# A change to a kernel

A Trainium2 kernel in Tile. Each change is traced through the code before it is run; then its result is given, and at the end why.

## The inputs

The reference program's inputs, by name, type and shape:

~~~text
L0_attn_x: float32 [4, 1024, 256]
L0_attn_w_attn: float32 [768, 256]
L0_attn_w_proj: float32 [256, 256]
L0_ffn_gate_w: float32 [8, 256]
L0_ffn_gate_b: float32 [8]
L0_ffn_expert_bias: float32 [8]
L0_ffn_w1: float32 [8, 256, 1024]
L0_ffn_b1: float32 [8, 1024]
L0_ffn_w2: float32 [8, 1024, 256]
L0_ffn_b2: float32 [8, 256]
~~~

## The kernel

This version passes the check below. Parts that the changes do not touch are left out, as marked.

~~~python
from contextlib import ExitStack
import concourse.bass as bass
import concourse.tile as tile
from concourse import mybir
from concourse.masks import make_identity
from concourse._compat import with_exitstack
F32 = mybir.dt.float32
F16 = mybir.dt.float16
BF16 = mybir.dt.bfloat16
I32 = mybir.dt.int32
AF = mybir.ActivationFunctionType
ALU = mybir.AluOpType
AX = mybir.AxisListType
ET = mybir.EngineType
PSUM = bass.MemoryType.PSUM
DRAM = bass.MemoryType.DRAM
SX = 2.0 ** 11
SNUM = 2.0 ** -25
ONE = 2.0 ** 10
CAP = 6
SURE = 3
WQB = 2
GA = 4
GB = 2
TB2 = 2
TA = 2
PREP_GAP = 9
MAN = 0
LR = 80
NORM_ACT = (0, 1)
NPE = 32
LX = 8
AHEAD = 4
RB = 6
YB = 1
LOS = 2
LAG = (8, 20)
PK = 1
PL = 2
ND = 4
NE = 6
SHARE = 1.3
EPS_LN = 1e-5
EPS_DEN = 1e-6
BIG = 1.5 * 2.0 ** 30
PRODUCTS = ((0, 0), (0, 1), (1, 0))
@with_exitstack
def kernel_body(
    ctx: ExitStack,
    tc: tile.TileContext,
    x: bass.AP,
# ... lines 52 to 61 left out
):
    nc = tc.nc
    B, T, D = x.shape
    E, _, FF = w1.shape
    P = 128
    N = B * T
    NT = N // P
    TB = T // P
    KD = D // P
    KF = FF // P
    NP = D // 32
    BLK = 2 * P
    NJ = E * CAP
    xf = x.rearrange("b t d -> (b t) d")
    of = out.rearrange("b t d -> (b t) d")
    cp = ctx.enter_context(tc.tile_pool(name="const", bufs=1))
    dp = ctx.enter_context(tc.tile_pool(name="dram", bufs=1, space=DRAM))
    ps = ctx.enter_context(tc.tile_pool(name="ps", bufs=1, space=PSUM))
    def psum(name, dt=F32, tag="R"):
        return ps.tile([P, 512 if dt == F32 else 1024], dt, tag=tag, name=name, bufs={"R": RB, "Y": YB, "S": 1}[tag])
    xres = cp.tile([P, NT, D], F32, name="xres")
    def load_x(t0, t1):
        nc.sync.dma_start(xres[:, t0:t1, :], xf[t0 * P : t1 * P, :].rearrange("(t p) d -> p t d", p=P))
    idh = cp.tile([P, P], F16, name="idh")
    ones = cp.tile([P, P], F32, name="ones")
    nc.vector.memset(ones, 1.0)
    cmask = cp.tile([P, NP, 64], BF16, name="cmask")
    nc.vector.memset(cmask, SNUM)
    for h in range(2):
        nc.gpsimd.affine_select(
            cmask[64 * h : 64 * h + 64], cmask[64 * h : 64 * h + 64],
            [[0, NP], [1, 64]], ALU.is_ge, 0.0, base=0, channel_multiplier=-1,
        )
    smask = cp.tile([P, 2, NP, 17], BF16, name="smask")
    nc.vector.memset(smask, SNUM)
    nc.gpsimd.affine_select(
        smask, smask, [[0, 2], [-16, NP], [0, 17]], ALU.is_ge, 0.0, base=0, channel_multiplier=1
    )
    nc.gpsimd.affine_select(
        smask, smask, [[0, 2], [16, NP], [0, 17]], ALU.is_ge, 0.0, base=15, channel_multiplier=-1
    )
    mhalf = cp.tile([P, 8], F32, name="mhalf")
    nc.vector.memset(mhalf, -0.5)
    wqk = [cp.tile([P, KD, 3, 2, P], F16, name=f"wqkv{h}") for h in range(2)]
    wpj = [cp.tile([P, 2, D], F16, name=f"wpj{h}") for h in range(2)]
    wga = [cp.tile([P, KD, E], F16, name=f"wga{h}") for h in range(2)]
    scl = cp.tile([P, 8], F32, name="scl")
    cqk = cp.tile([P, 2], F32, name="cqk")
    sqk = cp.tile([P, 2], F32, name="sqk")
    cpj = cp.tile([P, 1], F32, name="cpj")
    cga = cp.tile([P, 1], F32, name="cga")
    epsd = cp.tile([P, 1], F32, name="epsd")
    gbt = cp.tile([P, E], F32, name="gbt")
    def pow2_root(p, v, tmp):
        nc.vector.tensor_scalar(tmp, v.bitcast(I32), 24, None, ALU.logical_shift_right)
        nc.vector.tensor_scalar(tmp, tmp, -1, 189, ALU.mult, ALU.add)
        nc.vector.tensor_scalar(p.bitcast(I32), tmp, 23, None, ALU.logical_shift_left)
    def weights_gen():
        wi = ep
        wall = wp.tile([P, WC], F32, name="wall", tag="wq", bufs=WQB).rearrange("p (c d) -> p c d", d=D)
        wr, wpr = wall[:, 0:6, :], wall[:, 6:8, :]
        load_x(0, 1)
        nc.sync.dma_start(wr[:, 0:4, :], w_attn[0 : 2 * D, :].rearrange("(c p) i -> p c i", p=P))
        load_x(1, 2)
        load_x(2, 4)
        nc.sync.dma_start(wr[:, 4:6, :], w_attn[2 * D :, :].rearrange("(c p) i -> p c i", p=P))
        nc.sync.dma_start(wpr, w_proj.rearrange("(c p) i -> p c i", p=P))
        for t in range(4, NT, 4):
            load_x(t, t + 4)
        rn = wi.tile([P, 9], F32, name="rn")
# ... lines 132 to 139 left out
        gb1 = wi.tile([P, E], F32, name="gb1")
        nc.gpsimd.dma_start(gb1, gate_b.rearrange("(o e) -> o e", o=1).to_broadcast((P, E)))
        nc.gpsimd.dma_start(gbt, expert_bias.rearrange("(o e) -> o e", o=1).to_broadcast((P, E)))
        yield
        for c in range(8):
            if c in (0, 1, 2, 3, 6):
                nc.scalar.activation(junk, wall[:, c, :], AF.Square, accum_out=rn[:, c : c + 1])
            else:
                nc.vector.scalar_tensor_tensor(
                    junkp, wall[:, c, :], 1.0, wall[:, c, :], ALU.mult, ALU.mult, accum_out=rn[:, c : c + 1]
# ... lines 150 to 152 left out
        rm = wi.tile([P, 5], F32, name="rm")
# ... lines 154 to 158 left out
        rd = wi.tile([5, 6], F32, name="rd")
        nc.vector.tensor_reduce(rd[:, 5:6], pr[:5, :P], AX.X, ALU.max)
        nc.vector.tensor_scalar(rd[:, 0:5], idf[:5, :5], rd[:, 5:6], None, ALU.mult)
        nc.tensor.matmul(pr[:, P : P + 5], ones[:5, :], rd[:, 0:5], start=True, stop=True)
        ra = wi.tile([P, 8], F32, name="ra")
        nc.vector.memset(ra[:, 7:8], 1.0)
        nc.vector.tensor_scalar(ra[:, 0:5], pr[:, P : P + 5], 0.5, 1e-30, ALU.mult, ALU.add)
        nc.vector.tensor_scalar(ra[:, 5:7], ra[:, 0:2], 512.0, 1.0, ALU.mult, ALU.add)
        pw = wi.tile([P, 8], F32, name="pw")
        pow2_root(pw, ra, wi.tile([P, 8], I32, name="pwi"))
        nc.vector.tensor_scalar(scl[:, 0:5], pw[:, 0:5], 2.0 ** 15, None, ALU.mult)
        yield
        def split(pt, shp, hi, lo, col):
            nc.scalar.activation(hi, shp(pt), AF.Copy, scale=scl[:, col : col + 1])
            for o in range(2):
                nc.vector.scalar_tensor_tensor(
                    lo[:, o], shp(pt)[:, o], scl[:, col : col + 1], hi[:, o], ALU.mult, ALU.subtract
                )
        for t3 in range(3):
            for k in range(KD):
# ... lines 179 to 181 left out
                split(
                    pt,
                    lambda a: a.rearrange("i (p o d) -> i o p d", o=2, d=16),
                    wqk[0][:, k, t3].rearrange("i o (p d) -> i o p d", d=16),
                    wqk[1][:, k, t3].rearrange("i o (p d) -> i o p d", d=16),
# ... lines 187 to 189 left out
            if t3 == 0:
                ci = wi.tile([P, 5], F32, name="ciw")
# ... lines 192 to 203 left out
        wg = wi.tile([P, KD * E], F32, name="wsg")
        nc.vector.tensor_scalar(wg, pt, scl[:, 4:5], None, ALU.mult)
        nc.vector.tensor_copy(wga[0].rearrange("p k e -> p (k e)"), wg)
        nc.vector.tensor_tensor(
            wga[1].rearrange("p k e -> p (k e)"), wg, wga[0].rearrange("p k e -> p (k e)"), ALU.subtract
        )
        yield
# ... lines 211 to 225 left out
    def on(t, f, *a):
        if 0 <= t < NT:
            f(t, *a)
    NR = 8
    xT = cp.tile([P, NR, 2 * KD, P], F16, name="xT")
    xn_d = dp.tile([N, 2 * D], F16, name="xn_d")
    lns = {}
    GROUPS = ((0, 2), (2, 4), (4, 8), (8, 16), (16, 24), (24, 32))
    group_of = {t: g for g, (a, b) in enumerate(GROUPS) for t in range(a, b)}
    def ln_stats(t):
# ... lines 236 to 238 left out
        if j == 0:
            lns[g] = dict(
                mv=lp.tile([P, n, 2], F32, name=f"mv{g}"), ve=lp.tile([P, n], F32, name=f"ve{g}"),
                rs=lp.tile([P, n], F32, name=f"rs{g}"),
            )
        d = lns[g]
        st = lp.tile([P, 6], F32, name="st", bufs=4)
        nc.vector.bn_stats(st, xres[:, t, :])
        nc.vector.bn_aggr(d["mv"][:, j, :], st)
        if t == b - 1:
            nc.vector.tensor_scalar(d["ve"], d["mv"][:, :, 1], EPS_LN, None, ALU.add)
            nc.gpsimd.tensor_tensor(d["rs"], d["ve"], mhalf[:, :n], ALU.pow)
    def ln_rstd(g):
        d = lns[g]
        q0 = lp.tile([P, 8], F32, name="q0", bufs=2)[:, : d["rs"].shape[1]]
        nc.vector.tensor_tensor(q0, d["rs"], d["rs"], ALU.mult)
        nc.vector.tensor_tensor(q0, q0, d["ve"], ALU.mult)
        nc.vector.tensor_scalar(q0, q0, -0.5 * SX, 1.5 * SX, ALU.mult, ALU.add)
        nc.vector.tensor_tensor(d["rs"], d["rs"], q0, ALU.mult)
    def ln_norm(t):
        d, j = lns[group_of[t]], t - GROUPS[group_of[t]][0]
        xs = lp.tile([P, D], F32, name="xs", bufs=3)
        nc.vector.tensor_scalar(xs, xres[:, t, :], d["mv"][:, j, 0:1], d["rs"][:, j : j + 1], ALU.subtract, ALU.mult)
        if t % 2 == 0:
            lns["xh", t // 2] = lp.tile([P, 2, 2, D], F16, name="xh", bufs=2)
        xh = lns["xh", t // 2][:, t % 2]
        nc.scalar.copy(xh[:, 0, :], xs)
        lns["xs", t] = xs
    def ln_lo(t):
        xs, xh = lns.pop(("xs", t)), lns["xh", t // 2]
        nc.gpsimd.tensor_tensor(xh[:, t % 2, 1, :], xs, xh[:, t % 2, 0, :], ALU.subtract)
        if t % 2 == 1:
            rows = slice((t - 1) * P, (t + 1) * P)
            nc.sync.dma_start(
                xn_d[rows, :].rearrange("(p t) d -> p (t d)", p=P), xh.rearrange("p t h d -> p (t h d)")
            )
    def ln_tr(t):
        xh = lns["xh", t // 2]
        if t % 2 == 0:
            lns["xT", t // 2] = (
                xT[:, t : t + 2] if t < NR else lp.tile([P, 2, 2 * KD, P], F16, name="xts", bufs=2)
# ... lines 280 to 288 left out
    def load_xT(t):
        r = t % NR
        nc.sync.dma_start_transpose(
            xT[:, r : r + 2].rearrange("p t c r -> p (t c) r"),
            xn_d[t * P : (t + 2) * P, :].rearrange("(p t) d -> p (t d)", p=P),
        )
    def gate_tiles(g):
        lg = psum(f"lg{g}")[:, : 2 * E].rearrange("p (t e) -> p t e", e=E)
        xt = lns.pop(("xT", g))
        for t in range(2):
            i = 0
            for hx, hw in PRODUCTS:
                for k in range(KD):
                    nc.tensor.matmul(lg[:, t, :], xt[:, t, 2 * hx + k, :], wga[hw][:, k, :], start=(i == 0), stop=(i == 5))
                    i += 1
        nc.vector.scalar_tensor_tensor(
            lgs[:, :, 2 * g : 2 * g + 2].rearrange("p e t -> p t e"), lg, cga, gbt.unsqueeze(1).to_broadcast((P, 2, E)), ALU.mult, ALU.add
        )
    gidx = cp.tile([P, NJ], I32, name="gidx")
    sidx = cp.tile([P, NJ], I32, name="sidx")
    cnt = cp.tile([P, E], I32, name="cnt")
    cntf = cp.tile([P, E], F32, name="cntf")
    fm = cp.tile([P, NT], F32, name="fm")
    rank = cp.tile([P, NT], F32, name="rank")
    RGROUPS = ((0, 12), (12, 24), (24, 32))
    rt = {}
    def iota(rp, name, shape, pattern, base=0, mult=0, dt=F32):
        t = rp.tile([P] + shape, dt, name=name)
        nc.gpsimd.iota(t, pattern, base=base, channel_multiplier=mult, allow_small_or_imprecise_dtypes=True)
        return t
    def route_setup(rp):
# ... lines 320 to 328 left out
        for i, (a, b) in enumerate(RGROUPS):
            later = rp.tile([P, E, b - a], F32, name=f"later{i}")
# ... lines 331 to 333 left out
    def route_group(rp, g):
# ... lines 335 to 337 left out
        def tmp(name, dt=F32):
            return rp.tile([P, RGROUPS[0][1]], dt, name=name)[:, :n]
# ... lines 340 to 343 left out
        eq = rp.tile([P, E, RGROUPS[0][1]], F32, name="eq")[:, :, :n]
# ... lines 345 to 348 left out
        oh = rp.tile([P, E * n], F16, name=f"oh{g}")
# ... lines 350 to 354 left out
        for _ in range(0 if last else LAG[0]):
# ... lines 356 to 359 left out
        cum = rp.tile([P, E * n], F32, name=f"cum{g}")
# ... lines 361 to 368 left out
        cur = rp.tile([P, E * n], F32, name=f"cur{g}")
# ... lines 370 to 382 left out
        CH = 4
# ... lines 384 to 399 left out
        for _ in range(0 if last else LAG[1]):
# ... lines 401 to 409 left out
        if not last:
            rt["pf"] = rp.tile([P, 2 * NJ], F16, name="pf")
# ... lines 412 to 414 left out
        pa = rp.tile([P, NJ], F32, name="pa")
# ... lines 416 to 420 left out
    def route_end(rp):
        pl = rt["place"].rearrange("p (e i) -> p e i", e=E)
        nc.vector.tensor_tensor(pl, pl, cntf.unsqueeze(2).to_broadcast((P, E, CAP)), ALU.is_ge)
        gf = rp.tile([P, NJ], F32, name="gf")
        nc.vector.tensor_copy(gf, gidx)
        nc.vector.scalar_tensor_tensor(sidx, rt["place"], 2.0 * N, gf, ALU.mult, ALU.add)
    WC = KD * FF
    WQ = WC // 2
    WA = WC + KF
    WB = WC + 1 + D
    wp = ctx.enter_context(tc.tile_pool(name="wts", bufs=1))
    wts = [[wp.tile([P, n], F32, name=f"w{m}_{i}") for m, n in enumerate((WA, WB))] for i in range(2)]
    b1t = wp.tile([P, E + 1, KF], F32, name="b1t")
    nsq = wp.tile([P, E + 1, 8], F32, name="nsq")
    prep = {}
    def bias_load():
        b1r = wts[1][0][: KF * E, :P]
        nc.scalar.dma_start(b1r, b1.rearrange("e (c f) -> (e c) f", f=P))
        return b1r
    def bias_tr(b1r):
        nc.vector.memset(nsq, 0.0)
        pb = psum("pb")[:, : E * KF]
        nc.tensor.transpose(pb, b1r, idf[: KF * E, : KF * E])
        nc.vector.tensor_copy(b1t[:, :E, :].rearrange("p e c -> p (e c)"), pb)
    def halves(e, m):
        wt = wts[e % 2][m]
        ws = wt[:, :WC].bitcast(F16)
        return ws[:, :WC], ws[:, WC:], wt[:, WC:]
    def expert_load(e, m):
        wq = wp.tile([P, WC], F32, name="wq", bufs=WQB)
        if m == 0:
            nc.sync.dma_start(wq.rearrange("p (k f) -> p k f", k=KD), w1[e].rearrange("(k p) f -> p k f", p=P))
        else:
            nc.sync.dma_start(wq.rearrange("p (k d) -> p k d", k=KF), w2[e].rearrange("(k p) d -> p k d", p=P))
        prep["wq", m] = wq
    def expert_norm(e, m, i):
        hi, _, _ = halves(e, m)
        if m == 0 and i == 0:
            nc.scalar.activation(hi[:, :KF], b1t[:, e, :], AF.Square, scale=0.125, accum_out=nsq[:, e, 4:5])
        q = prep["wq", m][:, i * WQ : (i + 1) * WQ]
        acc = nsq[:, e, 2 * m + i : 2 * m + i + 1]
        if m in NORM_ACT or e == 0:
            nc.scalar.activation(hi[:, :WQ], q, AF.Square, accum_out=acc)
        else:
            nc.vector.scalar_tensor_tensor(hi[:, :WQ], q, 1.0, q, ALU.mult, ALU.mult, accum_out=acc)
    def expert_total(e):
        n2 = nsq[:, e, 0:4].rearrange("p (m i) -> p m i", i=2)
        nc.vector.tensor_tensor(nsq[:, e, 4:5], nsq[:, e, 4:5], nsq[:, e, 0:1], ALU.add)
        nc.vector.tensor_copy(nsq[:, e, 5:6], nsq[:, e, 2:3])
        nc.vector.tensor_tensor(nsq[:, e, 4:6], nsq[:, e, 4:6], n2[:, :, 1], ALU.add)
        pn = psum(f"pn{e}")[:, 0:2]
        nc.tensor.matmul(pn, ones, nsq[:, e, 4:6], start=True, stop=True)
        prep["pn"] = pn
    def expert_scale(e):
        prep["sc"] = sc = wp.tile([P, 10], F32, name="sce", bufs=2)
        nc.vector.tensor_scalar(sc[:, 6:8], prep.pop("pn"), 0.5, 1e-30, ALU.mult, ALU.add)
        pow2_root(sc[:, 0:2], sc[:, 6:8], sc[:, 8:10].bitcast(I32))
        nc.vector.tensor_scalar(sc[:, 2:4], sc[:, 0:2], 2.0 ** 14, None, ALU.mult)
        nc.vector.tensor_scalar(halves(e, 0)[2][:, :KF], b1t[:, e, :], sc[:, 0:1], 2.0 ** 10, ALU.mult, ALU.mult)
        nc.vector.scalar_tensor_tensor(sc[:, 4:5], sc[:, 0:1], 2.0 ** 24, sc[:, 1:2], ALU.mult, ALU.mult)
        nc.vector.reciprocal(halves(e, 1)[2][:, 0:1], sc[:, 4:5])
    def expert_hi(e, m, i):
        hi, _, _ = halves(e, m)
        q = slice(i * WQ, (i + 1) * WQ)
        nc.scalar.activation(hi[:, q], prep["wq", m][:, q], AF.Copy, scale=prep["sc"][:, 2 + m : 3 + m])
    def expert_lo(e, m, i):
        hi, lo, _ = halves(e, m)
        q = slice(i * WQ, (i + 1) * WQ)
        for h in range(LOS):
            q = slice(i * WQ + h * (WQ // LOS), i * WQ + (h + 1) * (WQ // LOS))
            nc.vector.scalar_tensor_tensor(
                lo[:, q], prep["wq", m][:, q], prep["sc"][:, 2 + m : 3 + m], hi[:, q], ALU.mult, ALU.subtract
            )
    def prep_gen(e):
        if e >= E:
            return
        for m in range(2):
            for i in range(2):
                expert_norm(e, m, i)
                yield
        for _ in range(PREP_GAP):
            yield
        expert_total(e)
        nc.sync.dma_start(halves(e, 1)[2][:, 1 : 1 + D], b2[e : e + 1, :].to_broadcast((P, D)))
        yield
        yield
        expert_scale(e)
        last = None
        for m in range(2):
            for i in range(2):
                expert_hi(e, m, i)
                if last:
                    expert_lo(e, *last)
                last = (m, i)
                yield
        expert_lo(e, *last)
        if e + 1 < E:
            expert_load(e + 1, 0)
            expert_load(e + 1, 1)
        yield
    actx = ctx.enter_context(ExitStack())
    fp = actx.enter_context(tc.tile_pool(name="attf", bufs=2))
    hp = actx.enter_context(tc.tile_pool(name="atth", bufs=2))
    yp = actx.enter_context(tc.tile_pool(name="atty", bufs=2))
    one = actx.enter_context(tc.tile_pool(name="atto", bufs=1))
    NST = 2
    qst = [one.tile([96, NP, BLK], F16, name=f"qst{i}") for i in range(NST)]
    kst = [one.tile([96, 2, NP, BLK], F16, name=f"kst{i}") for i in range(NST)]
    NV = 4
    vfs = [[one.tile([P, 2 * 2 * NP * 17], F16, name=f"v{i}_{h}") for h in range(2)] for i in range(NV)]
    vts = [[v.rearrange("p (o q e) -> p o q e", o=2, e=17) for v in vs] for vs in vfs]
    def clear_gen():
        for i in range(NV):
            nc.gpsimd.memset(vfs[i][0].bitcast(F32), 0.0)
            nc.gpsimd.memset(vfs[i][1].bitcast(F32), 0.0)
            nc.gpsimd.memset(vts[i][0][0:64, 0, :, 16:17], ONE)
            nc.gpsimd.memset(vts[i][0][64:128, 1, :, 16:17], ONE)
            yield
            if i < NST:
                nc.gpsimd.memset(kst[i].bitcast(F32), 0.0)
                yield
    ectx = ctx.enter_context(ExitStack())
    ep = lp = ectx.enter_context(tc.tile_pool(name="early", bufs=1))
    lgs = ep.tile([P, E, NT], F32, name="lgs")
    idf = ep.tile([P, P], F32, name="idf")
    make_identity(nc, idf)
    nc.vector.tensor_copy(idh, idf)
    onesh = ep.tile([P, P], F16, name="onesh")
    nc.vector.memset(onesh, 1.0)
    trih = ep.tile([P, P], F16, name="trih")
    nc.vector.memset(trih, -1.0)
    nc.gpsimd.affine_select(trih, trih, [[-1, P]], ALU.is_ge, 0.0, base=0, channel_multiplier=1)
    SW = 2 * NP * 17
    SH = NP * 17
    dds, exs, hls, kts, ahs, snap, pys, yhs, yTs, pSs, scs, sfs, pvs, yfs = {}, {}, {}, {}, {}, {}, {}, {}, {}, {}, {}, {}, {}, {}
    def qk_pe(g, t3):
        if t3 == 0:
            hls[g] = hp.tile([P, 2, 2, 2, BLK], F16, name="hl", bufs=4)
        r = 2 * g % NR
        pq = psum(f"pq{g}_{t3}").rearrange("p (o t) -> p o t", o=2)
        for o in range(2):
            i = 0
            for hw, hx in PRODUCTS:
                for k in range(KD):
                    nc.tensor.matmul(
                        pq[:, o, :].rearrange("p (a t) -> p a t", t=P), wqk[hw][:, k, t3, o, :], xT[:, r : r + 2, 2 * hx + k, :],
                        start=(i == 0), stop=(i == 5),
                    )
                    i += 1
        col = slice(t3, t3 + 1)
        ex = fp.tile([P, 2, BLK], F32, name="ex")
        nc.scalar.activation(ex, pq, AF.Exp, scale=cqk[:, col])
        x1 = fp.tile([P, 2, BLK], F32, name="x1")
        nc.scalar.activation(x1, pq, AF.Identity, scale=cqk[:, col], bias=1.0)
        exs[g, t3] = (ex, x1)
    def qk_phi(g, t3):
        ex, x1 = exs[g, t3]
        nc.vector.scalar_tensor_tensor(ex, ex, 1.0, x1, ALU.min, ALU.max)
        nc.scalar.activation(hls[g][:, 0, :, t3, :], ex, AF.Copy, scale=sqk[:, t3 : t3 + 1])
    def qk_lo(g, t3):
        ex, _ = exs.pop((g, t3))
        hl = hls[g]
        nc.vector.scalar_tensor_tensor(
            hl[:, 1, :, t3, :], ex, sqk[:, t3 : t3 + 1], hl[:, 0, :, t3, :], ALU.mult, ALU.subtract
        )
        dd = dp.tile([2, 2, P, BLK], F16, name=f"qk_d{t3}", bufs=3)
        nc.sync.dma_start(dd.rearrange("h o r t -> r h o t"), hl[:, :, :, t3, :])
        dds[g, t3] = dd
    def stack_in(g, t3):
        dd = dds.pop((g, t3))
        dst = qst[g % NST] if t3 == 0 else kst[g % NST]
        for o in range(2):
            for j in range(3):
                rw = slice(48 * o + 16 * j, 48 * o + 16 * j + 16)
                h = ((0, 0, 1), (0, 1, 0))[t3][j]
                nc.sync.dma_start(
                    dst[rw] if t3 == 0 else dst[rw, o], dd[h, o].rearrange("(p d) t -> d p t", d=16)
                )
    def v_pe(t):
        vt = vts[t % NV]
        pv = psum(f"pv{t}")[:, : 2 * P].rearrange("p (c f) -> p c f", c=2)
        for c in range(2):
            cs = slice(64 * c, 64 * c + 64)
            for o in range(2):
                i = 0
                for hx, hw in PRODUCTS:
                    for k in range(KD):
                        nc.tensor.matmul(
                            pv[64 * o : 64 * o + 64, c, :], xT[:, t % NR, 2 * hx + k, cs], wqk[hw][:, k, 2, o, :],
                            start=(i == 0), stop=(i == 5),
                        )
                        i += 1
        pvs[t] = []
        for o in range(2):
            rw = slice(64 * o, 64 * o + 64)
            pvo = pv[rw].rearrange("p c (q e) -> p (c q) e", e=16)
            nc.scalar.mul(vt[0][rw, o, :, 0:16], pvo, 2.0 ** -15)
            pvs[t].append(pvo)
    def v_lo(t):
        vt = vts[t % NV]
        for o, pvo in enumerate(pvs.pop(t)):
            rw = slice(64 * o, 64 * o + 64)
            nc.vector.scalar_tensor_tensor(
                vt[1][rw, o, :, 0:16], pvo, 2.0 ** -15, vt[0][rw, o, :, 0:16], ALU.mult, ALU.subtract
            )
    def ktr_part(t):
        hl, tl = hls[t // 2], t % 2
        pk = psum(f"pk{t}", F16)[:, : 4 * P].rearrange("p (h c f) -> p h c f", h=2, c=2)
        for h in range(2):
            for c in range(2):
                for o in range(2):
                    nc.tensor.transpose(
                        pk[64 * o : 64 * o + 64, h, c, :],
                        hl[:, h, o, 1, tl * P + 64 * c : tl * P + 64 * c + 64], idh,
                    )
        kts[t] = yp.tile([P, 2, 2, P], F16, name="kt", bufs=3)
        nc.scalar.copy(kts[t], pk)
    def score_part(t, c):
        g, tl = t // 2, t % 2
        qs, ks = qst[g % NST], kst[g % NST]
        lt = slice(tl * P + 64 * c, tl * P + 64 * c + 64)
        pc = psum(f"pc{t}_{c}").rearrange("p (q t) -> p q t", q=NP)
        for q in range(NP):
            for o in range(2):
                nc.tensor.matmul(pc[64 * o : 64 * o + 64, q, :], ks[:, o, q, lt], qs[:, q, lt], start=True, stop=True)
        sc = fp.tile([P, NP, 64], F32, name="sc", bufs=2)
        nc.vector.tensor_tensor(sc, pc, cmask, ALU.mult)
        scs[t, c] = sc
    def score_split(t, c):
        sc = scs.pop((t, c))
        ah = hp.tile([P, NP, 64], F16, name="ah", bufs=4)
        al = hp.tile([P, NP, 64], F16, name="al", bufs=4)
        nc.scalar.copy(ah, sc)
        nc.gpsimd.tensor_tensor(al, sc, ah, ALU.subtract)
        ahs[t, c] = (ah, al)
    def state_part(t, c):
        ch = 2 * (t % TB) + c
        if ch == 2 * TB - 1:
            return
        if ch == 0:
            pSs[0] = psum(f"pS{t}", tag="S")[:, :SW]
        pS, kt, vt = pSs[0], kts[t], vts[t % NV]
        for i, (hk, hv) in enumerate(PRODUCTS):
            nc.tensor.matmul(
                pS.rearrange("p (o f) -> p o f", o=2), kt[:, hk, c, :],
                vt[hv][:, :, c * NP : (c + 1) * NP, :].rearrange("p o q e -> p o (q e)"),
                start=(ch == 0 and i == 0), stop=(i == 2), skip_group_check=(ch > 0),
            )
        sf = yp.tile([P, SW], F32, name="sf")
        nc.vector.tensor_tensor(sf, pS, smask.rearrange("p o q e -> p (o q e)"), ALU.mult)
        sfs[t, c] = sf
    def state_split(t, c):
        if (t, c) not in sfs:
            return
        sf = sfs.pop((t, c))
        sh = [yp.tile([P, SW], F16, name=f"sh{h}", bufs=4) for h in range(2)]
        nc.scalar.copy(sh[0], sf)
        nc.gpsimd.tensor_tensor(sh[1], sf, sh[0], ALU.subtract)
        snap[t, c] = sh
    def y_part(t, c):
# ... lines 681 to 684 left out
        py, hl, vt = pys[t], hls[g], vts[t % NV]
        lt = slice(tl * P + 64 * c, tl * P + 64 * c + 64)
        rw = slice(64 * c, 64 * c + 64)
        first = True
        if ch > 0:
            sh = snap.pop((t, 0) if c == 1 else (t - 1, 1))
            for o in range(2):
                for hq, hs in PRODUCTS:
# ... lines 693 to 696 left out
                    first = False
        aa = ahs.pop((t, c))
        for q in range(NP):
            for i, (ha, hv) in enumerate(PRODUCTS):
                nc.tensor.matmul(
                    py[rw, :, q, :], aa[ha][:, q, :], vt[hv][:, :, c * NP + q, :],
                    start=first, stop=(q == NP - 1 and i == 2),
                )
                first = False
        if c == 0:
            return
        pyf = pys.pop(t).rearrange("p o q e -> p (o q) e")
        dn = yp.tile([P, 2 * NP], F32, name="dn")
        nc.vector.tensor_scalar(dn, pyf[:, :, 16], epsd, 1.0 / ONE, ALU.add, ALU.mult)
        nc.vector.reciprocal(dn, dn)
        yf = yp.tile([P, 2 * NP, 16], F32, name="yf")
        nc.vector.tensor_tensor(yf, pyf[:, :, 0:16], dn.unsqueeze(2).to_broadcast((P, 2 * NP, 16)), ALU.mult)
        yh = yp.tile([P, 2, D], F16, name="yh")
        yff = yf.rearrange("p q e -> p (q e)")
        nc.gpsimd.tensor_scalar(yh[:, 0, :], yff, 1.0, 0.0, ALU.mult, ALU.add)
        yhs[t] = (yh, yff)
    def y_lo(t):
        yh, yff = yhs[t]
        nc.vector.tensor_tensor(yh[:, 1, :], yff, yh[:, 0, :], ALU.subtract)
    def ytr_part(t):
        yh, _ = yhs.pop(t)
        pt = psum(f"pyt{t}", F16)[:, : 4 * P].rearrange("p (c t) -> p c t", c=4)
        for c in range(4):
            nc.tensor.transpose(pt[:, c, :], yh[:, c // 2, (c % 2) * P : (c % 2 + 1) * P], idh)
        yTs[t] = yp.tile([P, 4, P], F16, name="yT")
        nc.scalar.copy(yTs[t], pt)
    def proj_part(t):
        yT = yTs.pop(t)
        po = psum(f"po{t}")[:, :D]
        i = 0
        for hy, hw in PRODUCTS:
            for o in range(2):
                nc.tensor.matmul(po, yT[:, 2 * hy + o, :], wpj[hw][:, o, :], start=(i == 0), stop=(i == 5))
                i += 1
        nc.vector.scalar_tensor_tensor(xres[:, t, :], po, cpj, xres[:, t, :], ALU.mult, ALU.add)
    def take(gen, n):
        for _ in range(n):
            if next(gen, "done") == "done":
                return False
        return True
    yt_d = dp.tile([N, D], F32, name="yt_d")
    NYO = 3
    scatters = []
    slot = {}
    def gather_tile(j, rows=None):
        if j % 2 == 0:
            slot[j // 2, "xg"] = tp.tile([P, 2, 2 * D], F16, name="xg", bufs=GB)
        nc.gpsimd.indirect_dma_start(
            out=slot[j // 2, "xg"][:, j % 2, :], out_offset=None, in_=xn_d[:, :],
            in_offset=bass.IndirectOffsetOnAxis(ap=gidx[:, j : j + 1] if rows is None else rows, axis=0),
        )
    def transpose_tiles(j, n=2):
        xg = slot.pop((j // 2, "xg"))
        xgt = tp.tile([P, 2, 4, P], F16, name="xgt", bufs=TB2)
        nc.sync.dma_start_transpose(
            xgt[:, :n].rearrange("p t c r -> p (t c) r"), xg[:, :n, :].rearrange("p t d -> p (t d)")
        )
        for i in range(n):
            slot[j + i, "xT"] = xgt[:, i]
    def w1_part(j, p):
        xgt = slot[j, "xT"]
        hi, lo, bs = halves(j // CAP, 0)
        w = [h.rearrange("p (k f) -> p k f", k=KD) for h in (hi, lo)]
        ph = psum(f"ph{j}_{p}")[:, : 2 * P].rearrange("p (c t) -> p c t", c=2)
        for c in range(2):
            fs = slice((2 * p + c) * P, (2 * p + c + 1) * P)
            i = 0
            for hw, hx in PRODUCTS:
                for k in range(KD):
                    nc.tensor.matmul(ph[:, c, :], w[hw][:, k, fs], xgt[:, 2 * hx + k, :], start=(i == 0), stop=(i == 5))
                    i += 1
        hf = tp.tile([P, 2, P], F32, name="hf", bufs=2)
        for c in range(2):
            nc.scalar.activation(
                hf[:, c, :], ph[:, c, :], AF.Relu, bias=bs[:, 2 * p + c : 2 * p + c + 1], scale=2.0 ** -15
            )
        slot[j, "hf", p] = hf
    def h_split(j, p):
        hf = slot.pop((j, "hf", p))
        if p == 0:
            slot[j, "hs"] = [tp.tile([P, KF, P], F16, name=f"hs{h}", bufs=2) for h in range(2)]
        hs = slot[j, "hs"]
        cs = slice(2 * p, 2 * p + 2)
        nc.vector.tensor_copy(hs[0][:, cs, :], hf)
        nc.vector.tensor_tensor(hs[1][:, cs, :], hf, hs[0][:, cs, :], ALU.subtract)
    def w2_part(j, p):
        hi, lo, extra = halves(j // CAP, 1)
        w = [h.rearrange("p (k d) -> p k d", k=KF) for h in (hi, lo)]
        hs = slot[j, "hs"]
        if p == 0:
            slot[j, "py"] = psum(f"pye{j}")[:, :D]
        py = slot[j, "py"]
        for c in (2 * p, 2 * p + 1):
            for i, (hh, hw) in enumerate(PRODUCTS):
                nc.tensor.matmul(
                    py, hs[hh][:, c, :], w[hw][:, c, :], start=(c == 0 and i == 0), stop=(c == KF - 1 and i == 2)
                )
        if p == KF // 2 - 1:
            slot.pop((j, "py"))
            slot.pop((j, "hs"))
            slot.pop((j, "xT"))
            nc.vector.scalar_tensor_tensor(yos[j % NYO], py, extra[:, 0:1], extra[:, 1 : 1 + D], ALU.mult, ALU.add)
    def scatter_tile(j):
        ins = nc.gpsimd.indirect_dma_start(
            out=yt_d[:, :], out_offset=bass.IndirectOffsetOnAxis(ap=sidx[:, j : j + 1], axis=0), in_=yos[j % NYO],
            in_offset=None, bounds_check=N - 1, oob_is_err=False,
        )
        for s in scatters:
            tc.declare_no_dep(ins.ins, s.ins, reason="the slots scatter to distinct rows")
        scatters.append(ins)
    NW = KF // 2
    def slot_items(j):
        def first():
            if j + GA < NJ:
                gather_tile(j + GA)
            if j % 2 == 0 and j + TA < NJ:
                transpose_tiles(j + TA)
        def w1(p):
            w1_part(j, p)
            if p > 0:
                h_split(j, p - 1)
        def w2(p):
            if p == 0:
                h_split(j, NW - 1)
            w2_part(j, p)
        def w1_w2():
            for p in range(NW):
                w1(p)
            for p in range(NW):
                w2(p)
        e, i = j // CAP, j % CAP
        if i == 0:
            slot["ne"] = nc.values_load(
                cnt[0:1, e : e + 1], engines=(ET.PE, ET.Activation, ET.DVE), min_val=0, max_val=N
            )
        yield 0.3, first
        if i < SURE:
            for p in range(NW):
                yield 0.65, lambda: w1(p)
            for p in range(NW):
                yield 0.65, lambda: w2(p)
        else:
            def arm():
                with tc.If(slot["ne"] > i * P):
                    w1_w2()
            yield (4.5, 2.5, 1.5)[i - SURE], arm
        yield 0, lambda: scatter_tile(j)
    def overflow():
        NO = NT - CAP
        tab_d = dp.tile([NO * P, 1], I32, name="tab_d")
        ovx_d = dp.tile([NO, 1], I32, name="ovx_d")
        b1_d = dp.tile([E, P, KF], F32, name="b1_d")
        mi = wp.tile([P, 2], I32, name="mi")
        mf = wp.tile([P, 1], F32, name="mf")
        nc.vector.tensor_reduce(mf, cntf, AX.X, ALU.max)
        nc.vector.tensor_copy(mi[:, 0:1], mf)
        most = nc.values_load(mi[0:1, 0:1], min_val=0, max_val=N)
        with tc.If(most > CAP * P):
            xw = wp.tile([P, WC], F32, name="xw", tag="wq", bufs=WQB)
            at = [0]
            def tmp(n, dt=F32):
                t = xw[:, at[0] : at[0] + n]
                at[0] += n
                return t if dt == F32 else t.bitcast(dt)
            oi = tmp(E, I32)
            ns, inc, exc, one1 = tmp(E), tmp(E), tmp(E), tmp(E)
            nc.vector.tensor_scalar(ns, cntf, float(-CAP * P), 0.0, ALU.add, ALU.max)
            nc.vector.tensor_scalar(oi, ns, P - 1.0, None, ALU.add)
            nc.vector.tensor_scalar(oi, oi, 7, None, ALU.logical_shift_right)
# ... lines 871 to 873 left out
            nc.vector.tensor_tensor(exc, inc, ns, ALU.subtract)
            pos, hit = tmp(NT), tmp(NT)
            posi, tok = tmp(NT, I32), tmp(NT, I32)
            nc.vector.tensor_scalar(hit, rank, CAP * P - 0.5, float(2 * N), ALU.is_lt, ALU.mult)
            nc.vector.scalar_tensor_tensor(pos, rank, float(-CAP * P), hit, ALU.add, ALU.add)
            for e in range(E):
                nc.vector.tensor_scalar(hit, fm, float(E - e), exc[:, e : e + 1], ALU.is_equal, ALU.mult)
                nc.vector.scalar_tensor_tensor(pos, hit, float(P), pos, ALU.mult, ALU.add)
            nc.vector.tensor_copy(posi, pos)
            nc.gpsimd.iota(tok, [[2 * P, NT // 2], [1, 2]], base=0, channel_multiplier=2)
            none, kk, xe, xh = tmp(NO, I32), tmp(NO), tmp(NO), tmp(NO)
            nc.gpsimd.iota(none, [[0, NO]], base=N, channel_multiplier=0)
            nc.sync.dma_start(tab_d.rearrange("(k p) o -> p (k o)", p=P), none)
            nc.gpsimd.iota(kk, [[1, NO]], base=0, channel_multiplier=0, allow_small_or_imprecise_dtypes=True)
            nc.vector.memset(xe, 0.0)
            for e in range(E - 1):
# ... lines 890 to 892 left out
            nc.vector.tensor_copy(xi, xe)
            nc.sync.dma_start(ovx_d.rearrange("k o -> o k"), xi[0:1, :])
            nc.sync.dma_start(b1_d.rearrange("e p c -> p e c"), b1t[:, :E, :])
            for t in range(NT):
                nc.gpsimd.indirect_dma_start(
                    out=tab_d[:, :], out_offset=bass.IndirectOffsetOnAxis(ap=posi[:, t : t + 1], axis=0),
                    in_=tok[:, t : t + 1], in_offset=None, bounds_check=NO * P - 1, oob_is_err=False,
                )
            ids = wp.tile([P, 2], I32, name="ids")
            with tc.For_i(0, NO, 1) as k:
                nc.sync.dma_start(mi[0:1, 1:2], ovx_d[bass.ds(k, 1), :])
                ex = nc.values_load(mi[0:1, 1:2], engines=(ET.SP,), min_val=0, max_val=E - 1)
                nc.sync.dma_start(ids[:, 0:1], tab_d[bass.ds(k * P, P), :])
                nc.vector.tensor_scalar(ids[:, 1:2], ids[:, 0:1], N - 1, None, ALU.min)
                nc.sync.dma_start(b1t[:, E, :], b1_d[bass.ds(ex, 1)].rearrange("e p c -> p (e c)"))
                nc.sync.dma_start(halves(E, 1)[2][:, 1 : 1 + D], b2[bass.ds(ex, 1), :].to_broadcast((P, D)))
                nc.vector.memset(nsq[:, E, :], 0.0)
                for m in range(2):
                    wq = wp.tile([P, WC], F32, name="wqx", tag="wq", bufs=WQB)
                    if m == 0:
                        nc.sync.dma_start(
                            wq.rearrange("p (k f) -> p k f", k=KD),
                            w1[bass.ds(ex, 1)].rearrange("e (k p) f -> p (e k) f", p=P),
                        )
                    else:
                        nc.sync.dma_start(
                            wq.rearrange("p (k d) -> p k d", k=KF),
                            w2[bass.ds(ex, 1)].rearrange("e (k p) d -> p (e k) d", p=P),
                        )
                    prep["wq", m] = wq
                    for i in range(2):
                        expert_norm(E, m, i)
                expert_total(E)
                expert_scale(E)
                for m in range(2):
                    for i in range(2):
                        expert_hi(E, m, i)
                        expert_lo(E, m, i)
                j = E * CAP
                gather_tile(j, ids[:, 1:2])
                transpose_tiles(j, 1)
                for p in range(NW):
                    w1_part(j, p)
                    h_split(j, p)
                for p in range(NW):
                    w2_part(j, p)
                nc.gpsimd.indirect_dma_start(
                    out=yt_d[:, :], out_offset=bass.IndirectOffsetOnAxis(ap=ids[:, 0:1], axis=0), in_=yos[j % NYO],
                    in_offset=None, bounds_check=N - 1, oob_is_err=False,
                )
    def attn_items(n):
        qg, qt = (n + 5) // 2, (n + 5) % 2
        has_q = qg < NT // 2
        yield 0.4, lambda: on(n + 1, score_part, 0)
        yield 0.9, lambda: on(n + 2, v_pe)
        yield 0.3, lambda: on(n + 2, ktr_part)
        if n + LX >= NR and (n + LX) % 2 == 0:
            yield 0, lambda: on(n + LX, load_xT)
        yield 0, lambda: on(n + 1, score_split, 0)
        yield 0.3, lambda: on(n - 1, ytr_part)
        yield 0, lambda: on(n + 2, v_lo)
        yield 0.7, lambda: on(n, y_part, 0)
        yield 0.3, lambda: on(n + 1, state_part, 0)
        if has_q:
            yield 1.3, lambda: qk_pe(qg, qt)
        yield 0, lambda: on(n + 1, state_split, 0)
        yield 0.6, lambda: on(n - 1, proj_part)
        yield 0.4, lambda: on(n + 1, score_part, 1)
        if has_q:
            yield 0, lambda: qk_phi(qg, qt)
        yield 0.7, lambda: on(n, y_part, 1)
        yield 0, lambda: on(n + 1, score_split, 1)
        if 0 <= n + 4 < NT:
            yield 0, lambda: stack_in((n + 4) // 2, (n + 4) % 2)
        yield 0.3, lambda: on(n + 1, state_part, 1)
        if has_q:
            yield 0, lambda: qk_lo(qg, qt)
        yield 0, lambda: on(n, y_lo)
        yield 0, lambda: on(n + 1, state_split, 1)
    def mix(a, b, share):
        ca = cb = 0.0
        for cost, f in a:
            f()
            ca += cost
            while cb < share * ca:
                got = next(b, None)
                if got is None:
                    break
                got[1]()
                cb += got[0]
    def ln_ticks(p0):
        stats = 2 * p0
        for k in range(p0, NT // 2 + 3):
            while stats < min(NT, 2 * (k + AHEAD)):
                ln_stats(stats)
                stats += 1
            if 2 * k < NT:
                g = group_of[2 * k]
                if GROUPS[g][0] == 2 * k:
                    ln_rstd(g)
                ln_norm(2 * k)
                yield
                ln_norm(2 * k + 1)
                yield
                ln_lo(2 * k)
                ln_lo(2 * k + 1)
                yield
            on(2 * k - 2, ln_tr)
            on(2 * k - 1, ln_tr)
            yield
            g = k - 2
            if 0 <= g < NT // 2:
                gate_tiles(g)
                lns["gated"] = 2 * g + 2
                yield
    def route_gen():
        for i, (_, b) in enumerate(RGROUPS):
            while lns.get("gated", 0) < b:
                yield
            yield from route_group(ep, i)
        route_end(ep)
        yield
    def step(gen, upto, state):
        while state[0] < upto and next(gen, "end") != "end":
            state[0] += 1
    if True:
        wg, cg = weights_gen(), clear_gen()
        next(wg)
        b1r = bias_load()
        expert_load(0, 0)
        ln_stats(0)
        ln_stats(1)
        next(wg)
        ln_stats(2)
        ln_stats(3)
        next(wg)
        ln_rstd(0)
        for t in (0, 1):
            ln_norm(t)
        for t in (0, 1):
            ln_lo(t)
        take(wg, 2)
        for t in (0, 1):
            ln_tr(t)
        take(wg, 3)
        ln_rstd(1)
        for t in (2, 3):
            ln_norm(t)
        for t in (2, 3):
            ln_lo(t)
        take(cg, 20)
        for t in (2, 3):
            ln_tr(t)
        route_setup(ep)
        lng, rg = ln_ticks(2), route_gen()
        pg = prep_gen(0)
        lc, pc, wc = [0], [0], [0]
        for n in range(-5, -5 + NE):
            items = list(attn_items(n))
            for i, (c, f) in enumerate(items):
                f()
                k = n + 5 + (i + 1) / len(items)
                step(wg, 20 * k, wc)
                last = lc[0]
                step(lng, LR * k / ND, lc)
                take(rg, max(lc[0] - last, 2))
                if k > PK and "b1" not in prep:
                    prep["b1"] = bias_tr(b1r)
                    expert_load(0, 1)
                step(pg, 20 * (k - PK) / PL, pc)
        for _ in pg:
            pass
        while take(lng, 1):
            take(rg, 2)
        for _ in rg:
            pass
        ectx.close()
        tp = ctx.enter_context(tc.tile_pool(name="et", bufs=2))
        yos = [tp.tile([P, D], F32, name=f"yo{i}", bufs=1) for i in range(NYO)]
        for y in yos:
            nc.vector.memset(y, 0.0)
        for j in range(GA):
            gather_tile(j)
            if j % 2 == 1 and j < TA:
                transpose_tiles(j - 1)
        def slots():
            for e in range(E):
                pg = prep_gen(e + 1)
                for j in range(e * CAP, (e + 1) * CAP):
                    for got in slot_items(j):
                        yield got
                        yield 0, lambda: next(pg, None)
                for _ in pg:
                    pass
            yield 0, overflow
        sg = slots()
        for n in range(-5 + NE, NT + 2):
            mix(attn_items(n), sg, SHARE)
        for _, f in sg:
            f()
        for c in range(NT // 2):
            if c % 4 == 0:
                yw = wp.tile([P, WC], F32, name="yw", tag="wq", bufs=WQB).rearrange("p (t d) -> p t d", d=D)
            ya = yw[:, 2 * (c % 4) : 2 * (c % 4) + 2, :]
            rows = slice(c * 2 * P, (c + 1) * 2 * P)
            nc.sync.dma_start(ya, yt_d[rows, :].rearrange("(p t) d -> p t d", p=P))
            nc.vector.tensor_tensor(ya, ya, xres[:, 2 * c : 2 * c + 2, :], ALU.add)
            nc.scalar.dma_start(of[rows, :].rearrange("(t p) d -> p t d", p=P), ya)
_INS = [
    "L0_attn_x", "L0_attn_w_attn", "L0_attn_w_proj", "L0_ffn_gate_w", "L0_ffn_gate_b",
    "L0_ffn_expert_bias", "L0_ffn_w1", "L0_ffn_b1", "L0_ffn_w2", "L0_ffn_b2",
]
_OUTS = [((4, 1024, 256), "float32")]
def kernel(**inputs):
    import numpy as _np
    import concourse.bacc as _bacc
    import concourse.tile as _tile
    from concourse import mybir as _mybir
    from concourse.bass_utils import run_bass_kernel_spmd as _run
    nc = _bacc.Bacc("TRN2", target_bir_lowering=False, num_devices=1)
    arrays, args = {}, []
    for name in _INS:
        a = _np.ascontiguousarray(inputs[name])
        arrays[f"in_{name}_dram"] = a
        args.append(nc.dram_tensor(f"in_{name}_dram", a.shape, _mybir.dt.from_np(a.dtype), kind="ExternalInput").ap())
    for i, (shape, dtype) in enumerate(_OUTS):
        dt = _mybir.dt.from_np(_np.dtype(dtype))
        args.append(nc.dram_tensor(f"out_{i}_dram", shape, dt, kind="ExternalOutput").ap())
    with _tile.TileContext(nc) as tc:
        kernel_body(tc, *args)
    r = _run(nc, [arrays], core_ids=[0])
    got = tuple(r.results[0][f"out_{i}_dram"] for i in range(len(_OUTS)))
    return got[0]
~~~

## The check

Each version is built for the chip and then run in the instruction-level simulator with its race detector on. The run must end, and the outputs must be finite and agree with the reference within bounds. A version can fail by a data race, a semaphore race, a deadlock, NaN or inf, wrong values, a read of memory that it has not written, or a refusal by the build. The simulator fills memory that was never written with NaN and refuses most reads of bytes that still belong to an earlier tile. Tile gives a tile its slot at its first write; tiles of one tag take their slots in the order in which the code first writes them, while other ready work may be reordered; a deadlock over slots is found when the kernel is built.

## Change 1, to the kernel above

~~~diff
--- before.py
+++ after.py
@@ -31,6 +31,8 @@
 NPE = 32
 LX = 8
 AHEAD = 4
+NPOOL = 7
+L0 = 0
 RB = 6
 YB = 1
 LOS = 2
@@ -713,7 +715,7 @@
         nc.vector.tensor_tensor(yf, pyf[:, :, 0:16], dn.unsqueeze(2).to_broadcast((P, 2 * NP, 16)), ALU.mult)
         yh = yp.tile([P, 2, D], F16, name="yh")
         yff = yf.rearrange("p q e -> p (q e)")
-        nc.gpsimd.tensor_scalar(yh[:, 0, :], yff, 1.0, 0.0, ALU.mult, ALU.add)
+        nc.scalar.copy(yh[:, 0, :], yff)
         yhs[t] = (yh, yff)
     def y_lo(t):
         yh, yff = yhs[t]
@@ -743,21 +745,23 @@
     NYO = 3
     scatters = []
     slot = {}
+    def new_xg(j):
+        slot[j // 2, "xg"] = xgs[j // 2 % GB]
+    def new_xgt(j):
+        xgt = tp.tile([P, 2, 4, P], F16, name="xgt", bufs=TB2)
+        slot[j // 2, "xgt"] = xgt
+        for i in range(2):
+            slot[j + i, "xT"] = xgt[:, i]
     def gather_tile(j, rows=None):
-        if j % 2 == 0:
-            slot[j // 2, "xg"] = tp.tile([P, 2, 2 * D], F16, name="xg", bufs=GB)
         nc.gpsimd.indirect_dma_start(
             out=slot[j // 2, "xg"][:, j % 2, :], out_offset=None, in_=xn_d[:, :],
             in_offset=bass.IndirectOffsetOnAxis(ap=gidx[:, j : j + 1] if rows is None else rows, axis=0),
         )
     def transpose_tiles(j, n=2):
-        xg = slot.pop((j // 2, "xg"))
-        xgt = tp.tile([P, 2, 4, P], F16, name="xgt", bufs=TB2)
+        xg, xgt = slot.pop((j // 2, "xg")), slot.pop((j // 2, "xgt"))
         nc.sync.dma_start_transpose(
             xgt[:, :n].rearrange("p t c r -> p (t c) r"), xg[:, :n, :].rearrange("p t d -> p (t d)")
         )
-        for i in range(n):
-            slot[j + i, "xT"] = xgt[:, i]
     def w1_part(j, p):
         xgt = slot[j, "xT"]
         hi, lo, bs = halves(j // CAP, 0)
@@ -810,12 +814,28 @@
             tc.declare_no_dep(ins.ins, s.ins, reason="the slots scatter to distinct rows")
         scatters.append(ins)
     NW = KF // 2
+    def load_count(e):
+        slot["n", e] = nc.values_load(
+            cnt[0:1, e : e + 1], engines=(ET.PE, ET.Activation, ET.DVE, ET.Pool, ET.SP), min_val=0, max_val=N
+        )
+    def taken(j):
+        e, i = j // CAP, j % CAP
+        return tc.If(slot["n", e] > i * P) if i >= SURE else ExitStack()
+    def gather_slot(j):
+        if j % 2 == 0:
+            new_xg(j)
+        with taken(j):
+            gather_tile(j)
+    def transpose_slots(j):
+        new_xgt(j)
+        with taken(j):
+            transpose_tiles(j)
     def slot_items(j):
         def first():
             if j + GA < NJ:
-                gather_tile(j + GA)
+                gather_slot(j + GA)
             if j % 2 == 0 and j + TA < NJ:
-                transpose_tiles(j + TA)
+                transpose_slots(j + TA)
         def w1(p):
             w1_part(j, p)
             if p > 0:
@@ -830,22 +850,21 @@
             for p in range(NW):
                 w2(p)
         e, i = j // CAP, j % CAP
-        if i == 0:
-            slot["ne"] = nc.values_load(
-                cnt[0:1, e : e + 1], engines=(ET.PE, ET.Activation, ET.DVE), min_val=0, max_val=N
-            )
+        if i == 0 and e + 1 < E:
+            load_count(e + 1)
         yield 0.3, first
         if i < SURE:
             for p in range(NW):
                 yield 0.65, lambda: w1(p)
             for p in range(NW):
                 yield 0.65, lambda: w2(p)
+            yield 0, lambda: scatter_tile(j)
         else:
             def arm():
-                with tc.If(slot["ne"] > i * P):
+                with taken(j):
                     w1_w2()
+                    scatter_tile(j)
             yield (4.5, 2.5, 1.5)[i - SURE], arm
-        yield 0, lambda: scatter_tile(j)
     def overflow():
         NO = NT - CAP
         tab_d = dp.tile([NO * P, 1], I32, name="tab_d")
@@ -929,6 +948,8 @@
                         expert_hi(E, m, i)
                         expert_lo(E, m, i)
                 j = E * CAP
+                new_xg(j)
+                new_xgt(j)
                 gather_tile(j, ids[:, 1:2])
                 transpose_tiles(j, 1)
                 for p in range(NW):
@@ -1047,6 +1068,10 @@
         lng, rg = ln_ticks(2), route_gen()
         pg = prep_gen(0)
         lc, pc, wc = [0], [0], [0]
+        while lc[0] < L0:
+            step(lng, lc[0] + 2, lc)
+            take(wg, 3)
+            take(rg, 2)
         for n in range(-5, -5 + NE):
             items = list(attn_items(n))
             for i, (c, f) in enumerate(items):
@@ -1054,7 +1079,7 @@
                 k = n + 5 + (i + 1) / len(items)
                 step(wg, 20 * k, wc)
                 last = lc[0]
-                step(lng, LR * k / ND, lc)
+                step(lng, L0 + (LR - L0) * k / ND, lc)
                 take(rg, max(lc[0] - last, 2))
                 if k > PK and "b1" not in prep:
                     prep["b1"] = bias_tr(b1r)
@@ -1068,13 +1093,17 @@
             pass
         ectx.close()
         tp = ctx.enter_context(tc.tile_pool(name="et", bufs=2))
+        xgs = [tp.tile([P, 2, 2 * D], F16, name=f"xg{i}", bufs=1) for i in range(GB)]
+        for xg in xgs:
+            nc.vector.memset(xg[:, 1], 0.0)
         yos = [tp.tile([P, D], F32, name=f"yo{i}", bufs=1) for i in range(NYO)]
         for y in yos:
             nc.vector.memset(y, 0.0)
+        load_count(0)
         for j in range(GA):
-            gather_tile(j)
+            gather_slot(j)
             if j % 2 == 1 and j < TA:
-                transpose_tiles(j - 1)
+                transpose_slots(j - 1)
         def slots():
             for e in range(E):
                 pg = prep_gen(e + 1)
@@ -1085,19 +1114,46 @@
                 for _ in pg:
                     pass
             yield 0, overflow
-        sg = slots()
+            yield 0, lambda: slot.update(end=True)
+        FT = 4
+        def sums():
+            ys, todo = [], list(range(NT // FT))
+            for c in range(NT // FT):
+                while todo and len(ys) < 2 * WC // (FT * D):
+                    i = todo.pop(0)
+                    if i % (WC // (FT * D)) == 0:
+                        yw = wp.tile([P, WC], F32, name="yw", tag="wq", bufs=WQB)
+                    k = i % (WC // (FT * D)) * FT * D
+                    ya = yw[:, k : k + FT * D]
+                    for h in range(FT // 2):
+                        rows = slice((i * FT + 2 * h) * P, (i * FT + 2 * h + 2) * P)
+                        nc.sync.dma_start(
+                            ya[:, 2 * h * D : (2 * h + 2) * D], yt_d[rows, :].rearrange("(p t) d -> p (t d)", p=P)
+                        )
+                    ys.append(ya)
+                    yield
+                while done[0] < (c + 1) * FT:
+                    yield
+                ya = ys.pop(0).rearrange("p (t d) -> p t d", d=D)
+                eng = nc.gpsimd if c < NPOOL else nc.vector
+                for h in range(FT // 2):
+                    t = c * FT + 2 * h
+                    eng.tensor_tensor(ya[:, 2 * h : 2 * h + 2], ya[:, 2 * h : 2 * h + 2], xres[:, t : t + 2, :], ALU.add)
+                    (nc.gpsimd if c < NPOOL else nc.sync).dma_start(
+                        of[t * P : (t + 2) * P, :].rearrange("(t p) d -> p t d", p=P), ya[:, 2 * h : 2 * h + 2]
+                    )
+                    yield
+        sg, fg, done = slots(), sums(), [0]
         for n in range(-5 + NE, NT + 2):
             mix(attn_items(n), sg, SHARE)
+            done[0] = n
+            if slot.get("end"):
+                take(fg, 6)
         for _, f in sg:
             f()
-        for c in range(NT // 2):
-            if c % 4 == 0:
-                yw = wp.tile([P, WC], F32, name="yw", tag="wq", bufs=WQB).rearrange("p (t d) -> p t d", d=D)
-            ya = yw[:, 2 * (c % 4) : 2 * (c % 4) + 2, :]
-            rows = slice(c * 2 * P, (c + 1) * 2 * P)
-            nc.sync.dma_start(ya, yt_d[rows, :].rearrange("(p t) d -> p t d", p=P))
-            nc.vector.tensor_tensor(ya, ya, xres[:, 2 * c : 2 * c + 2, :], ALU.add)
-            nc.scalar.dma_start(of[rows, :].rearrange("(t p) d -> p t d", p=P), ya)
+        done[0] = NT
+        for _ in fg:
+            pass
 _INS = [
     "L0_attn_x", "L0_attn_w_attn", "L0_attn_w_proj", "L0_ffn_gate_w", "L0_ffn_gate_b",
     "L0_ffn_expert_bias", "L0_ffn_w1", "L0_ffn_b1", "L0_ffn_w2", "L0_ffn_b2",
~~~

### Trace

1. Hunks in order.
- Constants `NPOOL = 7`, `L0 = 0`.
- `y_part`: `yh[:, 0, :]` moves from Pool to ScalarE.
- `new_xg`/`new_xgt`: xg becomes an index into two fixed tiles `xgs`; xgt (tag "xgt", `bufs=TB2`) is created outside `transpose_tiles`.
- `load_count`, `taken`, `gather_slot`, `transpose_slots`: counts go to five engines, and gathers and transposes of slots i >= 3 sit under `tc.If`.
- `slot_items`: the count is loaded one expert ahead; the scatter of i >= 3 moves into the If.
- `overflow`: calls `new_xg(j)`, `new_xgt(j)` for j = 48.
- Warm-up `while lc[0] < L0`, and a new step target.
- Setup: `xgs`, memsets of `xg[:, 1]`, `load_count(0)`.
- Tail: `sums()` replaces the final loop, on tag "wq" (two slots), yt_d, xres and `of`, and it can interleave with late attention.

2. `nc.scalar.copy(yh[:, 0, :], yff)`: yff is [128, 256] fp32 in SBUF and the output is F16 in SBUF, legal for ScalarE. `y_lo` reads `yh[:, 0, :]` on VectorE afterwards, and Tile orders it. Multiplying by 1.0 and adding 0.0 gave the same values.

3. Warm-up. With L0 = 0 the while never runs, and `L0 + (LR - L0) * k / ND` is `LR * k / ND`. No effect.

4. Do the xg indices hold? Pair q uses `xgs[q % 2]`. Setup gathers j = 0..3 into pairs 0 and 1 (xgs[0], xgs[1]) and transposes pair 0 after j = 1. Slot 0 gathers 4 into xgs[0] half 0, after the pair 0 transpose, and transposes pair 1. Slot 1 gathers 5. Slot 2 gathers 6 into xgs[1], already transposed, then transposes pair 2. Middle, slot 16: gathers 20 (pair 10), transposes pair 9, filled at slots 14 and 15. Last: j = 44 transposes pair 23 (46 < 48); gathers stopped after j = 43. Each `slot.pop` meets an entry made by its even gather or by `new_xgt`. The order of reuse is correct in code, and Tile tracks WAR on these fixed tiles.

5. Can a transpose read unwritten bytes? Pairs hold i = (0,1), (2,3), (4,5), since CAP = 6 is even. The pair of i = 2 is transposed unconditionally, while i = 3 may not be gathered. Half 1 was zeroed by `nc.vector.memset(xg[:, 1], 0.0)`, or holds an older gather of the same persistent tile. Half 0 of that pair is always gathered. For i = 4, the transpose and the half 0 gather share `n > 512`; half 1 is gathered under `n > 640` or holds earlier contents. The memset closes this.

6. Is an unfilled xgt half consumed? Slot i = 3 reads `xgt[:, 1]` only in `with taken(j)`, under the condition of its gather. Slot i = 5 needs n > 640, which implies the i = 4 transpose ran. Slot i = 4 has the identical condition. Skipped slots read nothing.

7. xgt slots: at j = 2 the tile of pair 2 needs the slot of pair 0. Pair 0's readers are w1 of j = 0 and 1, both earlier in code; so even when its first write is inside an If unit, nothing later has to run for it. For j = 4, pair 3 replaces pair 1, whose readers j = 2 and 3 precede. No cycle.

8. Are counts there in time? `load_count(0)` comes before the first gathers, and gather 3 (i = 3) uses ("n", 0). `slot_items(6e)` loads e+1 before its first yield; the next expert's i = 3 is first asked for at i = 5 of e. For e = 7 nothing further is loaded, and `j + GA < NJ` stops the gathers. The engine tuple covers Pool (gather, scatter), SP (transpose), PE, ACT and DVE (the arm). cnt belongs to `cp` and is filled in routing, whose generator is drained before; its lines are partly left out. The eight entries stay in the dictionary; eight scalars per engine at most is a modest register need, though the limit is not stated.

9. Does skipping scatters lose rows? A slot with n <= i*128 holds no token, and `route_end` adds 2N to sidx for places >= the count, so its scatter wrote nothing in bounds. Full and partial slots are still scattered. A skipped slot leaves yos alone; slot j+3 overwrites the tile, with tracked WAR. In the arm, `scatter_tile(j)` follows `w2` of the last p, which writes `yos[j % NYO]` on VectorE; Tile orders that inside the block. `declare_no_dep` removes edges only between scatters to distinct rows.

10. DMAs inside an If that is not taken: would later waiters hang? Tile generates the semaphores, and overflow in the passing code already has scatters and plain DMAs inside an If, followed by unconditional yt_d reads. This is supported use, though the new Ifs are many more.

11. Transposes: all are issued from SP, `load_xT` included, so they are one stream; the Trainium skill's warning on DMA transposes concerns different streams. Placing some in an If does not change the issuing engine.

12. Overflow: j = 48 gives pair 24, xgs[0], half 0. `gather_tile(j, ids...)` writes it, `transpose_tiles(j, 1)` reads only `xg[:, :1]`, and w1 reads `xgt[:, 0]`. Both new_ calls precede their uses. `w2_part` pops its keys.

13. `sums()` sizes. wall is viewed as eight chunks of D = 256, so WC = 2048, and `FT * D` = 1024: two items per yw, `len(ys) < 4`. c = 0 loads i = 0..3 into yw1 and yw2. c = 1 holds three, so it loads i = 4 with a third yw while i = 1 in yw1 is still unread in code. Does that deadlock over two slots? The i = 4 DMA waits for yw1's release, which waits for i = 1's add and output DMA. Those are Pool work needing only the i = 1 data and xres, and neither depends on i = 4. The first write of yw3 is held while other ready work is scheduled, so yw1 is released. c = 2 loads i = 5 into yw3; c = 3 loads i = 6 in yw4 and needs i = 3's work, of the same shape; c = 4 loads 7. No cycle arises, only a stall.

14. Rows and order. Item i, half h reads rows (4i+2h)*128 onward as "(p t)", the same pairing as the old c = 2i+h, adds xres tiles 4c+2h and +1, and stores with "(t p)" as before. `done[0] = n` follows `mix` of n, whose `proj_part` handled n-1; `done >= 4(c+1)` means tiles up to 4c+3 are final. For c = 7, n = 32 handled tile 31. Reads of yt_d begin only after `slot.update(end=True)`, which follows overflow and all scatters.

15. Engines: c = 0..6 use fp32 SBUF tensor_tensor on Pool, legal, with stores from Pool; c = 7 uses VectorE and SP. Tile orders each store after its add, and no PSUM is touched. SBUF: xgs match the two former xg slots, and yw reuses "wq".

16. Weighing: no certain fault was found. The riskiest access is yw3's first write before yw1's last reader in code; it closes because the i = 1 add and store depend on nothing later. Next is the half-filled xg, closed by the memset. Remaining doubt is builder behaviour for many Ifs containing DMAs. The forecast is that it passes.

Verdict before the run: it passes the check (chance of passing: 77 in 100).

### Result

The version passed the check.

## Why change 1 passed

A near version read memory that it had not written, or went out of bounds:

~~~text
RuntimeError: Attempt to read data for sbuf tensor xg_3163 (id: 378) accessed memory that's potentially conflicting with
  - xg_2363 (line 749, id: 315)
~~~

From that version to this one:

~~~diff
--- before.py
+++ after.py
@@ -747,5 +747,5 @@
     slot = {}
     def new_xg(j):
-        slot[j // 2, "xg"] = tp.tile([P, 2, 2 * D], F16, name="xg", bufs=GB)
+        slot[j // 2, "xg"] = xgs[j // 2 % GB]
     def new_xgt(j):
         xgt = tp.tile([P, 2, 4, P], F16, name="xgt", bufs=TB2)
@@ -1094,4 +1094,7 @@
         ectx.close()
         tp = ctx.enter_context(tc.tile_pool(name="et", bufs=2))
+        xgs = [tp.tile([P, 2, 2 * D], F16, name=f"xg{i}", bufs=1) for i in range(GB)]
+        for xg in xgs:
+            nc.vector.memset(xg[:, 1], 0.0)
         yos = [tp.tile([P, D], F32, name=f"yo{i}", bufs=1) for i in range(NYO)]
         for y in yos:
~~~

It holds because each `xg` buffer is now one lasting tile with every byte written before the first whole-pair read. The weak place is the pair of slots i = 2 and i = 3: `transpose_slots` runs unconditionally for i = 2 and reads `xg[:, :n, :]` with n = 2, while `gather_tile` of i = 3 stands under `with taken(j)`. If expert e has at most 384 tokens, half 1 gets no gather for that pair. Then `xgs = [tp.tile(...)]` with `nc.vector.memset(xg[:, 1], 0.0)` leaves zeros there, or rows of an earlier gather into the same tile. The result stays unused, since `w1_w2` of i = 3 is under the same condition.

The near version made a new tile per pair, `tp.tile([P, 2, 2 * D], F16, name="xg", bufs=GB)`. When a half's gather is skipped, the bytes in the rotated slot still belong to the older tile. The message says this: a read for `xg_3163` met bytes that conflict with `xg_2363`. Both are `xg` tiles. Which pair they are is not printed, but half 0 is gathered before every transpose of its pair, so by the code only a half 1 whose gather was not taken can be left unwritten: that of i = 3, or that of i = 5 when the transpose for i = 4 is taken. The deciding rule, refusing a read of bytes of an earlier tile, is the checker's, shown by the message. The fixed tiles also let Tile order gather against transpose as accesses to one tile.

On a chip. No chip run of this version is shown, and a pass in the simulator leaves that open.

The trace in hindsight. Step 5 decided it: the trace named the half-filled pair and closed it with the memset. Step 16 ranked yw3's first write as riskiest and this pair only next, though the near version failed here.

Recounted: pairs 0 to 23, `xgs[q % 2]`, slot 16 gathering 20 and transposing pair 9, four items over two yw slots, and `done` reaching 32 for c = 7 all agree with the code.

Step 8's register need and step 10's waits after an untaken If rested on builder behaviour; the pass settles that this build and run accept them. Step 13's slot reasoning is settled for the build. Step 8 noted left-out routing lines.

To carry over. When a gather is put under a condition but a wider transpose of its tile is not, check that the ungathered half has been written in that same tile, not merely in an older tile of the rotating slot.
